# A change to a kernel

A Trainium2 kernel in raw Bass for eight cores. Each change is traced through the code before it is run; then its result is given, and at the end why.

## The inputs

From the reference program:

~~~python
kernel_name = 'mk_flamingo_gated_d1_seqx_r4_c58f4e'
~~~

The reference program's inputs, by name, type and shape, before any split over the cores:

~~~text
x: float32 [4, 1024, 256]
ctx_1024: float32 [4, 77, 256]
mask_BxS2_ff1: float32 [4, 77]
g_xattn: float32 [1]
g_ffn: float32 [1]
L0_xattn_wq: float32 [256, 256]
L0_xattn_wk: float32 [256, 256]
L0_xattn_wv: float32 [256, 256]
L0_xattn_ln_gamma: float32 [256]
L0_xattn_ln_beta: float32 [256]
L0_xattn_dense_w: float32 [256, 256]
L0_xattn_dense_b: float32 [256]
L0_ffn_wqkv: float32 [2, 256, 1536]
L0_ffn_q_scale: float32 [2, 64]
L0_ffn_k_scale: float32 [2, 64]
L0_ffn_wo: float32 [2, 512, 256]
L0_ffn_ln_g: float32 [2, 256]
L0_ffn_ln_b: float32 [2, 256]
L0_ffn_w1: float32 [2, 256, 1364]
L0_ffn_b1: float32 [2, 1364]
L0_ffn_w2: float32 [2, 682, 256]
L0_ffn_b2: float32 [2, 256]
~~~

## The kernel

This version passes the check below. Parts that the changes do not touch are left out, as marked.

~~~python
from contextlib import ExitStack
import numpy as np
import concourse.bass as bass
from concourse import mybir
from concourse.alu_op_type import AluOpType as ALU
ACT = mybir.ActivationFunctionType
AX = mybir.AxisListType
F32 = mybir.dt.float32
BF16 = mybir.dt.bfloat16
F32R = mybir.dt.float32r
P = 128
D = 256
# ... lines 13 to 32 left out
T = 6
# ... lines 34 to 42 left out
W1_PIECES = 4
# ... lines 44 to 79 left out
def program(nc, ctx_in, x_seq, x_own, xw_in, dw, rows_in, cols_in, kv_rows_in, wqkv, wo, w1, w2,
            tables_in, masks_in, blocks_in, ident_in, out):
    ctx = ExitStack()
    with ctx:
# ... lines 84 to 180 left out
        NORM_TILES = {"lnx": (XG, NXG), "lnq": (XG, NXG), "lno": (YG, NYG), "lnf": (YG, NYG)}
# ... lines 182 to 193 left out
        consts_set, vp_ones, column_zeroed, tanh_done, folded, tab_ready = sems(
            "consts_set vp_ones column_zeroed tanh_done folded tab_ready")
# ... lines 196 to 200 left out
        st_done, mv_done, ve_done, rs_done, std_inverted, normed = (
            {t: sem(f"{t}_{w}") for t in of}
            for w, of in (("stats", NORM_TILES), ("moments", NORM_TILES), ("var", NORM_TILES), ("rstd", ("lnq", "lno", "lnf")),
                          ("std_inverted", ("lnq", "lnf")), ("normed", ("lnq",))))
# ... lines 205 to 209 left out
        hT_ps, hT_ready, hTlo_ready, v_proj, k_proj, q_proj, v_ready = sems(
            "hT_ps hT_ready hTlo_ready v_proj k_proj q_proj v_ready")
        k_squared, k_summed, k_clipped, k_inverted = sems("k_squared k_summed k_clipped k_inverted")
        q_squared, q_summed, q_clipped, q_inverted = sems("q_squared q_summed q_clipped q_inverted")
        q_prod, khat_ready, k_prod, qT_ps, kT_ps, q_hi, q_lo, k_hi, k_lo = sems(
            "q_prod khat_ready k_prod qT_ps kT_ps q_hi q_lo k_hi k_lo")
# ... lines 216 to 230 left out
        def kv_before(l, t):
            return t if l == 0 else T + t - 1
        def q_before(l, t):
            return l * OWN + t - 1
# ... lines 235 to 279 left out
        def _(sp):
# ... lines 281 to 309 left out
            def load_shifted(l, t):
                half = slice(P, D)
# ... lines 312 to 339 left out
        def _(pool):
# ... lines 341 to 345 left out
            def inverse_std(t, k, done):
                pool.wait_ge(ve_done[t], k + 1)
                pool.tensor_tensor(rs_of[t, k][:, :], ve_of[t, k][:, :], minus_half[:, 0:NORM_TILES[t][0]], ALU.pow)\
                    .then_inc(done, 1)
            def rstd_and_shift(t, k):
                inverse_std(t, k, std_inverted[t])
                pool.wait_ge(std_inverted[t], k + 1)
                pool.tensor_tensor(nm_of[t, k][:, :], nm_of[t, k][:, :], rs_of[t, k][:, :], ALU.mult)\
                    .then_inc(rs_done[t], 1)
            pool.wait_ge(ctx_var, 1)
            pool.tensor_tensor(crs[:, :], cve[:, :], minus_half[0:CTX, 0:2], ALU.pow).then_inc(ctx_rstd, 1)
            rstd_and_shift("lnq", 0)
            rstd_and_shift("lnq", 1)
            rstd_and_shift("lnq", 2)
            rstd_and_shift("lnq", 3)
# ... lines 361 to 365 left out
            def scale_tables(l, tiles, done):
                pool.wait_ge((d_tab, d_tab1)[l], 16)
                pool.wait_ge(folded, 1)
                for i in range(2):
                    part = tab[:, l, tiles, i, :, :]
                    scale = row("qk_scale", HD, (l * 2 + i) * HD).unsqueeze(1).unsqueeze(1)
                    ins = pool.tensor_tensor(part, part, scale.to_broadcast((P, tiles.stop - tiles.start, 2, HD)), ALU.mult)
                ins.then_inc(done, 1)
# ... lines 374 to 381 left out
            scale_tables(0, slice(0, 2), tab_ready)
            split_attn(0, (2,))
            inverse_std("lno", 0, rs_done["lno"])
            add_beta((2, 3))
            inverse_std("lnf", 0, std_inverted["lnf"])
            pool.wait_ge(std_inverted["lnf"], 1)
            pool.wait_ge(d_cols, 16)
            pool.tensor_tensor(rs_of["lnf", 0][:, 0:1], rs_of["lnf", 0][:, 0:1], col("halo"), ALU.mult).then_inc(halo_normed, 1)
            pool.wait_ge(halo_normed, 1)
            pool.tensor_tensor(nm_of["lnf", 0][:, :], nm_of["lnf", 0][:, :], rs_of["lnf", 0][:, :], ALU.mult)\
                .then_inc(rs_done["lnf"], 1)
            inverse_std("lno", 1, rs_done["lno"])
            add_beta((4, 5))
            def invert_norms(t, n, half, clipped, inverted):
                c = slice(half * H, half * H + H)
                pool.wait_ge(clipped, n + 1)
                pool.tensor_tensor(rn[:, t % 2, c], ssum[:, n % 2, c], minus_half[:, 0:H], ALU.pow).then_inc(inverted, 1)
            def invert_k(l, t):
                invert_norms(t, kv_before(l, t), 0, k_clipped, k_inverted)
            def invert_q(l, t):
                invert_norms(t, q_before(l, t), 1, q_clipped, q_inverted)
            def rotate_keys(l, t):
                n = kv_before(l, t)
                pool.wait_ge(khat_ready, n + 1)
                pool.wait_ge(kT_ps, n)
                src = khat[:, :].rearrange("p (h d) -> p h d", h=H)
                pool.tensor_tensor(rot[:, 1, 0, :].rearrange("p (h d) -> p h d", h=H), src,
                                   tab[:, l, t:t + 1, 1, 0, :].to_broadcast((P, H, HD)), ALU.mult)
                dst = rot[:, 1, 1, :].rearrange("p (h a e) -> p h a e", h=H, a=2)
                src = khat[:, :].rearrange("p (h a e) -> p h a e", h=H, a=2)
                for a in range(2):
                    ins = pool.tensor_tensor(
                        dst[:, :, 1 - a, :], src[:, :, a, :],
                        tab[:, l, t:t + 1, 1, 1, a * 32:a * 32 + 32].to_broadcast((P, H, 32)), ALU.mult)
                ins.then_inc(k_prod, 1)
            def split_w1(l, piece, pieces):
                width = DC * 2 * HID // pieces
                part = slice(piece * width, (piece + 1) * width)
                pool.wait_ge(d_ffn_w, (l + 1) * 16 * 3)
                pool.tensor_tensor(w1_hi[:, part], w1_flat[:, part], ones[:, 0:1].to_broadcast((P, width)), ALU.mult)\
                    .then_inc(w1_rounded, 1)
                pool.wait_ge(w1_rounded, l * pieces + piece + 1)
                pool.tensor_tensor(w1_lo[:, part], w1_flat[:, part], f32(w1_hi[:, part]), ALU.subtract)\
                    .then_inc(w1_split, 1)
            def split_w2(l):
                parts = ((slice(0, MC), slice(0, NM - 1)), (slice(0, MW[-1]), slice(NM - 1, NM)))
# ... lines 428 to 435 left out
                                       ALU.subtract).then_inc(w2_split, 1)
            def group_rstd(l, g):
                n = len(GROUPS[g])
                pool.wait_ge(ffn_var, l * NG + g + 1)
                pool.tensor_tensor(frs[:, 0:n], fve[:, 0:n], minus_half[:, 0:n], ALU.pow).then_inc(ffn_rstd, 1)
            def split_hnT(l, g):
                pool.wait_ge(hnT_hi, (l * NG + g) * DC + 1)
                pool.tensor_tensor(hnTl[:, 0, 0:group_width(g)], hnT[:, 0, 0:group_width(g)],
                                   f32(hnTh[:, 0, 0:group_width(g)]), ALU.subtract).then_inc(hnT_lo0, 1)
            def add_b2(l, g):
                for t in GROUPS[g]:
                    pool.wait_ge(hn_ready, q_before(l, t) + 1)
                    if t + 1 < T:
                        pool.wait_ge(d_shifted[t + 1], (l + 1) * 48)
                    pool.tensor_tensor(state[:, t, :], state[:, t, :], row("b2", D, l * D), ALU.add).then_inc(b2_added, 1)
            def split_hid(l, g):
                width = len(GROUPS[g]) * P
                for m in range(NM):
                    pool.wait_ge(hid_hi, (l * NG + g) * NM + m + 1)
                    pool.tensor_tensor(hidl[0:MW[m], m, 0:width], hid[0:MW[m], m, 0:width],
                                       f32(hidh[0:MW[m], m, 0:width]), ALU.subtract).then_inc(hid_lo, 1)
            invert_k(0, 0)
            invert_k(0, 1)
            rstd_and_shift("lnf", 1)
            pool.wait_ge(ones_set, 1)
            for l in range(LAYERS):
# ... lines 462 to 485 stand in the diff
                split_hnT(l, 0)
                add_b2(l, 0)
                split_hid(l, 0)
                group_rstd(l, 1)
                split_hnT(l, 1)
                if l + 1 < LAYERS:
                    split_attn(l + 1, (2,))
                    split_hid(l, 1)
                    add_b2(l, 1)
                else:
                    add_b2(l, 1)
                    split_hid(l, 1)
        @block.scalar
        def _(act):
            def copy_ctxT():
                act.wait_ge(ctxT_ps, 1)
                act.activation(ctxT[:, :, 0:CTX], ps[6][:, 0:D].rearrange("p (c t) -> p c t", c=DC)[:, :, 0:CTX],
                               ACT.Copy).then_inc(ctxT_ready, 1)
            def normalise(t, k, src, dst):
                for j in range(NORM_TILES[t][0]):
                    act.wait_ge(rs_done[t], k + 1)
                    act.activation(dst(j), src(j), ACT.Identity, bias=nm_of[t, k][:, j:j + 1],
                                   scale=rs_of[t, k][:, j:j + 1]).then_inc(normed[t], 1)
            def x_in(k):
                act.wait_ge(xT_ps, k + 1)
                act.activation(xT_all[:, :, k * XG * P:(k + 1) * XG * P], xT_bank(k)[:, :].rearrange("p (c t) -> p c t", c=DC),
# ... lines 512 to 553 left out
            def inner_input(k):
                for j in range(YG):
                    t = k * YG + j
                    act.wait_ge(rs_done["lnf"], k + 1)
                    ins = act.activation(state[:, t, :], x1[:, t, :], ACT.Identity, bias=nm_of["lnf", k][:, j:j + 1],
                                         scale=rs_of["lnf", k][:, j:j + 1])
                    ins.then_inc(x_ready, 1)
            def copy_hT(l, t):
                act.wait_ge(hT_ps, kv_before(l, t) + 1)
                act.activation(xT[:, 0, :, 1 + t * P:1 + (t + 1) * P], hT_bank(t)[:, 0:D].rearrange("p (c t) -> p c t", c=DC),
                               ACT.Copy).then_inc(hT_ready, 1)
            def square_k(l, t):
                n = kv_before(l, t)
                act.wait_ge(k_summed, n)
                act.wait_ge(k_proj, n + 1)
                act.activation(sq[:, 0, :], k_bank(t)[:, :], ACT.Square).then_inc(k_squared, 1)
# ... lines 570 to 574 left out
            def copy_v(l, t):
                act.wait_ge(v_proj, kv_before(l, t) + 1)
                act.activation(values[:, value_slot(l, t), :], v_bank(t)[:, :], ACT.Copy).then_inc(v_ready, 1)
            def round_q(l, t):
                act.wait_ge(qT_ps, q_before(l, t) + 1)
                act.activation(qS[:, 0, :, :], ps[4][:, :].rearrange("p (h t) -> p h t", h=HP), ACT.Copy).then_inc(q_hi, 1)
            def round_k(l, t):
                act.wait_ge(kT_ps, kv_before(l, t) + 1)
                act.activation(kH[:, :, t, :], kT_bank(t)[:, :].rearrange("p (h t) -> p h t", h=HP), ACT.Copy)\
                   .then_inc(k_hi, 1)
            def exps(l, t, a):
                n = q_before(l, t)
                for i in range(4):
                    h = head_of(a, i)
                    act.wait_ge(maxed, 8 * n + 4 * a + i + 1)
                    act.activation(probs[:, a, i, :], probs[:, a, i, :], ACT.Exp, scale=-1.0,
                                   bias=minus_max[:, t % 2, h:h + 1], accum_out=lsum[:, t % 2, h:h + 1]).then_inc(exped, 1)
            def copy_pT(l, t, a):
                n = q_before(l, t)
                act.wait_ge(pT_ps, 2 * n + a + 1)
                act.wait_ge(pv_done, 2 * n)
                for i in range(2):
                    ins = act.activation(pT[:, a, 2 * i:2 * i + 2, :, :],
                                         ps[2 * a + i][:, :].rearrange("p (h b q) -> p h b q", h=2, b=2), ACT.Copy)
                ins.then_inc((pTA_ready, pTB_ready)[a], 1)
            def copy_o(l, t):
                n = q_before(l, t)
                act.wait_ge(pv_done, 2 * n + 2)
# ... lines 603 to 612 stand in the diff
                square_q(l, t + 1)
                if t + 2 < T:
# ... lines 615 to 624 stand in the diff
                    act.wait_ge(hnT_ps, (l * NG + g) * DC + (DC if g == 0 else c + 1))
                    act.activation(hnT[:, c, 0:group_width(g)], hnT_bank(g, c), ACT.Identity,
                                   bias=col("ln", l * 2 * DC + DC + c), scale=col("ln", l * 2 * DC + c)).then_inc(hnT_ready, 1)
            def gelu(l, g, m):
                act.wait_ge(expanded, (l * NG + g) * 2 * NM + 2 * m + (2 if g == 0 else 1))
                act.wait_ge(hid_ready, (l * NG + g) * NM + (m - 1 if m else 0))
                act.activation(gel[0:MW[m], m % 2, 0:group_width(g)], hidden_bank(g, m, 0)[0:MW[m]], ACT.Gelu,
                               bias=col("b1", l * 2 * NM + NM + m, parts=MW[m])).then_inc(gelu_ready, 1)
            act.preload_act_table_set("natural_log_exp_and_others")
            inner_input(0)
            copy_hT(0, 0)
            copy_hT(0, 1)
            square_k(0, 0)
            square_k(0, 1)
            square_q(0, 1)
            round_q(0, 1)
            inner_input(1)
            copy_v(0, 0)
            copy_v(0, 1)
# ... lines 644 to 650 stand in the diff
                    square_k(l, 1)
                    copy_v(l, 1)
# ... lines 653 to 662 stand in the diff
                copy_pT(l, T - 1, 0)
                copy_pT(l, T - 1, 1)
                act.preload_act_table_set("gelu_and_others")
                act.wait_ge(pv_done, 2 * q_before(l, T - 1) + 1)
                gelu(l, 0, 0)
                copy_o(l, T - 1)
                for m in range(1, NM):
                    gelu(l, 0, m)
                if l + 1 < LAYERS:
                    round_attn(l + 1)
                copy_hnT(l, 1)
                for m in range(NM):
                    gelu(l, 1, m)
                    if l + 1 < LAYERS:
                        if m == 2:
                            copy_hT(l + 1, 1)
                        if m == 3:
                            round_output(l + 1)
                        if m == 4:
                            copy_hT(l + 1, 2)
        @block.tensor
        def _(pe):
            def mean_of_weights():
                pe.wait_ge(d_xw, 16)
                pe.wait_ge(means_set, 1)
                for c in range(DC):
                    mm = pe.matmul(ps[7][:, 0:D], mean_w[:, :], xw[:, c, 0:D], start=(c == 0), stop=(c == DC - 1))
# ... lines 690 to 780 left out
            attend(0)
            transposes_q(3)
            attend(1)
            attend(2)
            attend(3)
            set_dense_b(0)
            set_dense_b(1)
            pe.wait_ge(att_ready, XG * 3)
            set_dense_b(2)
            transposes_att()
            dense()
            def transpose_h(l, t, after, count):
                pe.wait_ge(x_ready, inputs_ready(l, t))
                if count:
                    pe.wait_ge(after, count)
                for c in range(DC):
                    mm = pe.transpose(hT_bank(t)[:, c * P:(c + 1) * P], state[:, t, c * P:(c + 1) * P], ident[:, :])
                mm.then_inc(hT_ps, 1)
            def project(l, t, i, bank, done):
                pe.wait_ge(hTlo_ready, kv_before(l, t) + 1)
                for c in range(DC):
                    at = t * P + 1 - c
                    for n, (a, b) in enumerate(HALF_SPLIT):
                        mm = pe.matmul(bank[:, :], xT[:, a, c, at:at + P], wqkv_s[b][:, c, i * INNER:(i + 1) * INNER],
                                       start=(c == n == 0), stop=(c == DC - 1 and n == 2))
                mm.then_inc(done, 1)
# ... lines 807 to 812 stand in the diff
            def transpose_rotated(l, i, bank, done):
                for hp in range(HP):
                    for a in range(2):
                        mm = pe.matmul(bank[:, hp * P:(hp + 1) * P], rot[:, i, a, hp * P:(hp + 1) * P],
                                       ident[:, :], start=(a == 0), stop=(a == 1), is_transpose=True)
                mm.then_inc(done, 1)
            def transpose_q(l, t):
                pe.wait_ge(q_prod, q_before(l, t) + 1)
                pe.wait_ge(q_squared, q_before(l, t) + 1)
                transpose_rotated(l, 0, ps[4], qT_ps)
            def transpose_k(l, t):
                pe.wait_ge(k_prod, kv_before(l, t) + 1)
                transpose_rotated(l, 1, kT_bank(t), kT_ps)
            def score(l, t, a):
                n = q_before(l, t)
                pe.wait_ge((pTA_ready, pTB_ready)[a], n)
                if a == 0:
                    pe.wait_ge(q_hi, n + 1)
                    pe.wait_ge(q_lo, n + 1)
                    pe.wait_ge(k_hi, kv_before(l, t) + 1)
                    pe.wait_ge(k_lo, kv_before(l, t) + 1)
                for j in range(2):
                    for part, (b, keys) in enumerate(((0, kH), (1, kH), (0, kL))):
                        for i in range(2):
                            own = slice(HD * i, HD * i + HD)
                            mm = pe.matmul(score_of(a, 2 * i + j), qS[own, b, 2 * a + j, :],
# ... lines 839 to 850 left out
            def weigh(l, t, a):
                n = q_before(l, t)
                pe.wait_ge((pTA_ready, pTB_ready)[a], n + 1)
                pe.wait_ge(o_copied, n)
                if a == 0 and l == 0 and t == 1:
                    pe.wait_ge(y_centred, T)
                if a == 0:
                    pe.wait_ge(v_ready, kv_before(l, t) + 1)
                for j in range(2):
                    hp = 2 * a + j
                    for b in range(2):
                        for half in range(2):
                            h = 2 * hp + half
                            mm = pe.matmul(ps[7][half * HD:(half + 1) * HD, hp * P:(hp + 1) * P],
                                           values[:, value_slot(l, t - 1 + b), h * HD:(h + 1) * HD],
                                           pT[:, a, 2 * half + j, b, :], start=(b == 0), stop=(b == 1))
                mm.then_inc(pv_done, 1)
            def spread_linv(l, t):
                pe.wait_ge(linv_wide_ready, q_before(l, t) + 1)
                for hp in range(HP):
                    mm = pe.transpose(linv_bank(t)[:, hp * P:(hp + 1) * P],
                                      linv_wide[:, hp * P:(hp + 1) * P], ident[:, :])
                mm.then_inc(linv_spread, 1)
            def project_out(l, t):
                pe.wait_ge(attn_lo_pool, 4 + 2 * l)
                pe.wait_ge(oTlo_ready, q_before(l, t) + 1)
                for hp in range(HP):
                    for n, (a, b) in enumerate(HALF_SPLIT):
                        mm = pe.matmul(ps[6][:, 0:D], oT[:, a, hp, :], wo_s[b][:, hp, :],
# ... lines 880 to 892 stand in the diff
                transpose_p(l, t, 0)
                transpose_p(l, t, 1)
                if t > 1:
# ... lines 896 to 911 stand in the diff
                for c in range(DC):
                    for j, t in enumerate(GROUPS[g]):
                        pe.wait_ge(hn_ready, q_before(l, t) + 1)
                        mm = pe.transpose(hnT_bank(g, c)[:, j * P:(j + 1) * P], hn[:, j, c * P:(c + 1) * P], ident[:, :])
                    mm.then_inc(hnT_ps, 1)
            def expand(l, g, m):
                base = l * NG + g
                if g:
                    pe.wait_ge(hid_ready, base * NM + (m - 1 if m else 0))
                for part, off in ((0, HID), (1, 0)):
                    bank = hidden_bank(g, m, part)
                    for c in range(DC):
                        pe.wait_ge((hnT_lo0, hnT_lo1)[c], base + 1)
                        w = slice(off + m * MC, off + m * MC + MW[m])
                        for n, (i, j) in enumerate(HALF_SPLIT):
                            mm = pe.matmul(bank[0:MW[m]], w1_s[i][:, c, w], (hnTh, hnTl)[j][:, c, 0:group_width(g)],
                                           start=(c == n == 0), stop=(c == DC - 1 and n == 2))
                    mm.then_inc(expanded, 1)
            def contract(l, g, j):
                t = GROUPS[g][j]
                for m in range(NM):
                    pe.wait_ge(hid_lo, (l * NG + g) * NM + m + 1)
                    for k, (a, b) in enumerate(HALF_SPLIT):
                        mm = pe.matmul(output_bank(t), (hidh, hidl)[a][0:MW[m], m, j * P:(j + 1) * P],
                                       w2_s[b][0:MW[m], m, :], start=(m == k == 0), stop=(m == NM - 1 and k == 2))
                mm.then_inc(contracted, 1)
            transpose_h(0, 0, None, 0)
            transpose_h(0, 1, None, 0)
            pe.wait_ge(attn_lo_pool, 1)
            project_k(0, 0)
            project_k(0, 1)
            pe.wait_ge(attn_lo_pool, 2)
            project_q(0, 1)
            pe.wait_ge(attn_lo_pool, 3)
            project_v(0, 0)
            transpose_q(0, 1)
            transpose_k(0, 0)
# ... lines 949 to 964 stand in the diff
                expand(l, 0, 0)
                transpose_p(l, t, 0)
                pe.wait_ge(on_ready, q_before(l, t - 1) + 1)
                expand(l, 0, 1)
                transpose_p(l, t, 1)
                project_out(l, t - 1)
                weigh(l, t, 0)
                weigh(l, t, 1)
                expand(l, 0, 2)
                pe.wait_ge(hid_ready, l * NG * NM + 1)
                spread_linv(l, t)
                expand(l, 0, 3)
                pe.wait_ge(x_attn, q_before(l, t))
                project_out(l, t)
                expand(l, 0, 4)
                expand(l, 0, 5)
                pe.wait_ge(w2_split, (l + 1) * 2)
                contract(l, 0, 0)
                transpose_hn(l, 1)
                pe.wait_ge(x_attn, q_before(l, t) + 1)
                contract(l, 0, 1)
                more = l + 1 < LAYERS
                for m in range(NM):
                    expand(l, 1, m)
                    if more and m == 2:
                        transpose_h(l + 1, 1, x_ready, inputs_ready(l + 1, 2))
                    if more and m == 4:
                        transpose_h(l + 1, 2, hTlo_ready, kv_before(l + 1, 1) + 1)
                if more:
                    pe.wait_ge(attn_lo, 2 * (l + 1))
                    pe.wait_ge(attn_lo_pool, 4 + 2 * l + 1)
                    project_k(l + 1, 1)
                    project_q(l + 1, 1)
                pe.wait_ge(*((x_ready, inputs_ready(l + 1, 1)) if more else (summed_out, 1)))
                contract(l, 1, 0)
                if more:
                    pe.wait_ge(hTlo_ready, kv_before(l + 1, 2) + 1)
                    project_v(l + 1, 1)
                contract(l, 1, 1)
                if more:
                    transpose_q(l + 1, 1)
# ... lines 1006 to 1013 stand in the diff
            dve.memset(mean_w[:, :], 1.0 / D).then_inc(means_set, 1)
            dve.memset(ones[:, :], 1.0).then_inc(ones_set, 1)
            dve.memset(vp[:, :, P:KVC], 1.0).then_inc(vp_ones, 1)
            def moments(t, k, src):
                n = NORM_TILES[t][0]
                for j in range(n):
                    dve.bn_stats(st_of[t, k][:, j, :], src(j)).then_inc(st_done[t], 1)
                dve.wait_ge(st_done[t], n * (k + 1))
                for j in range(n):
                    dve.bn_aggr(mv_of[t, k][:, j, :], st_of[t, k][:, j, :]).then_inc(mv_done[t], 1)
                dve.wait_ge(mv_done[t], n * (k + 1))
            def stats(t, k, src, eps):
                moments(t, k, src)
                dve.tensor_scalar(nm_of[t, k][:, :], mv_of[t, k][:, :, 0], -1.0, None, ALU.mult)
                dve.tensor_scalar(ve_of[t, k][:, :], mv_of[t, k][:, :, 1], eps, None, ALU.add).then_inc(ve_done[t], 1)
            def centre_weights():
                dve.wait_ge(weights_mean, 1)
                dve.tensor_tensor(wq_c[:, :, :], xw[:, :, 0:D], ps[7][:, 0:D].unsqueeze(1).to_broadcast((P, DC, D)),
                                  ALU.subtract).then_inc(wq_centred, 1)
            def x_stats(k):
                dve.wait_ge(d_xq[k], 32)
                moments("lnx", k, lambda j: xq[:, XG * k + j, :])
                dve.tensor_scalar(ve_of["lnx", k][:, :], mv_of["lnx", k][:, :, 1], EPS5, EPS6, ALU.add, ALU.mult)\
                   .then_inc(ve_done["lnx"], 1)
            def q_stats(k):
                dve.wait_ge(queries_ps, k + 1)
# ... lines 1040 to 1100 left out
            def y_stats(k):
                dve.wait_ge(dense_done, (k + 1) * YG)
                stats("lno", k, lambda j: y_bank(k * YG + j), EPS6)
            def centre(k):
                for j in range(YG):
                    t = k * YG + j
                    dve.scalar_tensor_tensor(out=x1[:, t, :], in0=y_bank(t), scalar=mv_of["lno", k][:, j, 0:1], in1=gT[:, :],
                                             op0=ALU.subtract, op1=ALU.mult).then_inc(y_centred, 1)
            def residual(k):
                dve.wait_ge(beta_added, (k + 1) * YG)
                dve.wait_ge(rs_done["lno"], k + 1)
                dve.wait_ge(y_centred, (k + 1) * YG)
                for j in range(YG):
                    t = k * YG + j
                    dve.scalar_tensor_tensor(out=x1[:, t, :], in0=x1[:, t, :], scalar=rs_of["lno", k][:, j:j + 1],
                                             in1=state[:, t, :], op0=ALU.mult, op1=ALU.add).then_inc(x1_ready, 1)
                dve.wait_ge(x1_ready, (k + 1) * YG)
                stats("lnf", k, lambda j: x1[:, k * YG + j, :], EPS5)
            def scale_tables():
                dve.wait_ge(d_tab, 16)
                for i in range(2):
                    scale = row("qk_scale", HD, i * HD).unsqueeze(1)
                    for a in range(2):
                        ins = dve.tensor_tensor(tab[:, 0, :, i, a, :], tab[:, 0, :, i, a, :],
                                                scale.to_broadcast((P, T, HD)), ALU.mult)
                ins.then_inc(tab_ready, 1)
# ... lines 1127 to 1152 left out
            def split_hT(l, t):
                n = kv_before(l, t)
                dve.wait_ge(hT_ready, n + 1)
                part = slice(1 + t * P, 1 + (t + 1) * P)
                dve.tensor_tensor(xT[:, 1, :, part], hT_bank(t)[:, 0:D].rearrange("p (c t) -> p c t", c=DC),
                                  f32(xT[:, 0, :, part]), ALU.subtract).then_inc(hTlo_ready, 1)
            def split_oT(l, t):
                n = q_before(l, t)
                dve.wait_ge(on_ready, n + 1)
                dve.tensor_copy(oT[:, 0, :, :], onorm[:, :, :]).then_inc(oT_ready, 1)
                dve.wait_ge(oT_ready, n + 1)
                dve.tensor_tensor(oT[:, 1, :, :], onorm[:, :, :], f32(oT[:, 0, :, :]), ALU.subtract).then_inc(oTlo_ready, 1)
            def sum_squares(l, n, half, squared, summed, clipped):
                c = slice(half * H, half * H + H)
# ... lines 1167 to 1174 left out
            def sum_k(l, t):
                sum_squares(l, kv_before(l, t), 0, k_squared, k_summed, k_clipped)
# ... lines 1177 to 1188 left out
            def rotate_queries(l, t):
                n = q_before(l, t)
                dve.wait_ge(*((tab1_ready, 1) if l else (tab_ready, min(t, 2))))
                dve.wait_ge(q_proj, n + 1)
                dve.wait_ge(qT_ps, n)
                rotate(l, t, 0, ps[4][:, :], q_prod)
            def rotate_keys(l, t):
                dve.wait_ge(khat_ready, kv_before(l, t) + 1)
                dve.wait_ge(kT_ps, kv_before(l, t))
                rotate(l, t, 1, khat[:, :], k_prod)
            def normalise_keys(l, t):
                n = kv_before(l, t)
                dve.wait_ge(k_inverted, n + 1)
                dve.wait_ge(k_prod, n)
                dve.tensor_tensor(khat[:, :].rearrange("p (h d) -> p h d", h=H),
                                  k_bank(t)[:, :].rearrange("p (h d) -> p h d", h=H),
                                  rn[:, t % 2, 0:H].unsqueeze(2).to_broadcast((P, H, HD)), ALU.mult).then_inc(khat_ready, 1)
            def split_q(l, t):
                dve.wait_ge(q_hi, q_before(l, t) + 1)
                dve.tensor_tensor(qS[:, 1, :, :], ps[4][:, :].rearrange("p (h t) -> p h t", h=HP), f32(qS[:, 0, :, :]),
                                  ALU.subtract).then_inc(q_lo, 1)
            def split_k(l, t):
                dve.wait_ge(k_hi, kv_before(l, t) + 1)
                dve.tensor_tensor(kL[:, :, t, :], kT_bank(t)[:, :].rearrange("p (h t) -> p h t", h=HP), f32(kH[:, :, t, :]),
                                  ALU.subtract).then_inc(k_lo, 1)
# ... lines 1214 to 1224 left out
            def add_to_state(l, t):
                dve.wait_ge(wo_done, q_before(l, t) + 1)
                dve.tensor_tensor(state[:, t, :], ps[6][:, 0:D], state[:, t, :], ALU.add).then_inc(x_attn, 1)
            def invert_sums(l, t):
                n = q_before(l, t)
                dve.wait_ge(exped, 8 * n + 8)
                dve.reciprocal(linv[:, :], lsum[:, t % 2, :]).then_inc(linv_ready, 1)
                dve.wait_ge(linv_ready, n + 1)
                dve.wait_ge(linv_spread, n)
                dve.tensor_copy(linv_wide[:, :].rearrange("p (h d) -> p h d", h=H),
                                linv[:, :].unsqueeze(2).to_broadcast((P, H, HD))).then_inc(linv_wide_ready, 1)
            def normalise_o(l, t):
                n = q_before(l, t)
                dve.wait_ge(linv_spread, n + 1)
                dve.wait_ge(o_copied, n + 1)
                dve.tensor_tensor(onorm[:, :, :], oraw[:, :, :],
                                  linv_bank(t)[:, :].rearrange("p (h t) -> p h t", h=HP), ALU.mult).then_inc(on_ready, 1)
            def tile_stats(l, g, which):
                dve.wait_ge(ffn_rstd, l * NG + g)
                for j in which:
                    t = GROUPS[g][j]
                    dve.wait_ge(x_attn, q_before(l, t) + 1)
                    dve.bn_stats(fst[:, j, 0, :], state[:, t, 0:P]).then_inc(ffn_stats, 1)
                    dve.wait_ge(d_shifted[t], (l + 1) * 48)
                    dve.bn_stats(fst[:, j, 1, :], shifted[:, t, :]).then_inc(ffn_stats, 1)
            def group_var(l, g):
                n, before = len(GROUPS[g]), q_before(l, GROUPS[g][0])
                dve.wait_ge(ffn_stats, 2 * (before + n))
                for j in range(n):
                    dve.bn_aggr(fmv[:, j, :], fst[:, j, :, :]).then_inc(ffn_moments, 1)
                dve.wait_ge(ffn_moments, before + n)
                dve.tensor_scalar(fve[:, 0:n], fmv[:, 0:n, 1], EPS5, None, ALU.add).then_inc(ffn_var, 1)
            def group_apply(l, g):
                base = l * NG + g
                dve.wait_ge(ffn_rstd, base + 1)
                dve.wait_ge(hnT_ps, base * DC)
                for j, t in enumerate(GROUPS[g]):
                    dve.tensor_scalar(hn[:, j, 0:P], state[:, t, 0:P], fmv[:, j, 0:1], frs[:, j:j + 1],
                                      ALU.subtract, ALU.mult)
# ... lines 1264 to 1296 stand in the diff
                    dve.wait_ge(hnT_ready, (l * NG + g) * DC + c + 1)
                    dve.tensor_copy(hnTh[:, c, 0:width], hnT[:, c, 0:width]).then_inc(hnT_hi, 1)
                dve.wait_ge(hnT_hi, (l * NG + g + 1) * DC)
                dve.tensor_tensor(hnTl[:, 1, 0:width], hnT[:, 1, 0:width], f32(hnTh[:, 1, 0:width]), ALU.subtract)\
                   .then_inc(hnT_lo1, 1)
            def gate(l, g, m):
                base, width = l * NG + g, group_width(g)
                dve.wait_ge(gelu_ready, base * NM + m + 1)
                dve.wait_ge(expanded, base * 2 * NM + 2 * m + 2)
                dve.wait_ge(contracted, q_before(l, GROUPS[g][0]))
                dve.scalar_tensor_tensor(out=hid[0:MW[m], m, 0:width], in0=hidden_bank(g, m, 1)[0:MW[m]],
                                         scalar=col("b1", l * 2 * NM + m, parts=MW[m]), in1=gel[0:MW[m], m % 2, 0:width],
                                         op0=ALU.add, op1=ALU.mult).then_inc(hid_ready, 1)
                dve.wait_ge(hid_ready, base * NM + m + 1)
                dve.tensor_copy(hidh[0:MW[m], m, 0:width], hid[0:MW[m], m, 0:width]).then_inc(hid_hi, 1)
            def add_output(l, t):
                n = q_before(l, t)
                if l + 1 < LAYERS:
                    dve.wait_ge(b2_added, n + 1)
                    dve.wait_ge(contracted, n + 1)
                    dve.tensor_tensor(state[:, t, :], output_bank(t), state[:, t, :], ALU.add).then_inc(x_ready, 1)
                else:
                    dve.wait_ge(x1_gated, t)
                    dve.wait_ge(contracted, n + 1)
                    dve.scalar_tensor_tensor(out=x1[:, t, :], in0=output_bank(t), scalar=tanh_g[:, 1:2],
                                             in1=x1[:, t, :], op0=ALU.mult, op1=ALU.add).then_inc(summed_out, 1)
            def gate_state(l, t):
# ... lines 1324 to 1329 left out
                dve.tensor_tensor(lo, loaded, f32(hi), ALU.subtract).then_inc(attn_lo, 1)
            y_stats(0)
            centre(0)
            residual(0)
            y_stats(1)
            centre(1)
            dve.wait_ge(column_zeroed, 1)
            split_hT(0, 0)
            split_hT(0, 1)
            residual(1)
            sum_k(0, 0)
            sum_k(0, 1)
            rotate_queries(0, 1)
            normalise_keys(0, 0)
            rotate_keys(0, 0)
            normalise_keys(0, 1)
            rotate_keys(0, 1)
            sum_q(0, 1)
            split_q(0, 1)
            split_k(0, 0)
            split_hT(0, 2)
            split_k(0, 1)
            for l in range(LAYERS):
                last = l + 1 == LAYERS
                for t in range(1, T - 1):
                    step(l, t)
# ... lines 1356 to 1364 stand in the diff
                normalise_o(l, t)
                split_oT(l, t)
                gate(l, 0, 1)
                gate(l, 0, 2)
                add_to_state(l, t)
                tile_stats(l, 1, (0, 1))
                gate(l, 0, 3)
                gate(l, 0, 4)
                gate(l, 0, 5)
                tile_stats(l, 1, (2,))
                group_var(l, 1)
                group_apply(l, 1)
                if last:
                    for t in GROUPS[0]:
                        gate_state(l, t)
                round_hnT(l, 1)
                for t in GROUPS[0]:
                    add_output(l, t)
                if not last:
                    split_attn(l + 1, 0)
                    split_attn(l + 1, 1)
                for m in range(NM):
                    gate(l, 1, m)
                    if last and m == 2:
                        for t in GROUPS[1]:
                            gate_state(l, t)
# ... lines 1391 to 1398 left out
                else:
                    sum_k(l + 1, 1)
                    normalise_keys(l + 1, 1)
                    rotate_queries(l + 1, 1)
# ... lines 1403 to 1459 left out
~~~

## The check

Each version is built for the chip and then run in the instruction-level simulator with its race detector on. The run must end, and the outputs must be finite and agree with the reference within bounds. A version can fail by a data race, a semaphore race, a deadlock, NaN or inf, wrong values, a read of memory that it has not written, or a refusal by the build. The simulator fills memory that was never written with NaN and refuses most reads of bytes that still belong to an earlier tile.

## Change 1, to the kernel above

~~~diff
--- before.py
+++ after.py
@@ -462,24 +462,24 @@
                 if l:
                     pool.wait_ge(tab1_ready, 1)
                 for t in range(1, T):
+                    if t > 1 or l:
+                        invert_k(l, t)
+                        rotate_keys(l, t)
+                        if l == 0 and t == 2:
+                            inverse_std("lno", 2, rs_done["lno"])
+                            rstd_and_shift("lnf", 2)
                     if t == T - 1:
                         group_rstd(l, 0)
-                    if t > 1 or l:
-                        invert_k(l, t)
-                        if l == 0 and t == 2:
-                            rstd_and_shift("lnf", 2)
-                        rotate_keys(l, t)
+                    if t in (2, 3):
+                        split_w1(l, 2 * t - 4, W1_PIECES)
                     invert_q(l, t)
-                    if t == 1:
-                        if l == 0:
-                            scale_tables(0, slice(2, T), tab_ready)
-                            inverse_std("lno", 2, rs_done["lno"])
+                    if l == 0 and t == 1:
+                        scale_tables(0, slice(2, T), tab_ready)
                     if t == 2:
                         split_attn(l, (3,))
                     if t == T - 1 and l + 1 < LAYERS:
                         scale_tables(l + 1, slice(0, T), tab1_ready)
                     if t in (2, 3):
-                        split_w1(l, 2 * t - 4, W1_PIECES)
                         split_w1(l, 2 * t - 3, W1_PIECES)
                     if t == 4:
                         split_w2(l)
@@ -603,10 +603,8 @@
                 act.wait_ge(on_ready, n)
                 act.activation(oraw[:, :, :], ps[7][:, :].rearrange("p (h t) -> p h t", h=HP), ACT.Copy).then_inc(o_copied, 1)
             def step(l, t):
-                if t > 1:
-                    copy_o(l, t - 1)
                 exps(l, t, 0)
-                square_k(l, t + 1)
+                copy_v(l, t + 1)
                 exps(l, t, 1)
                 copy_pT(l, t, 0)
                 copy_pT(l, t, 1)
@@ -615,10 +613,9 @@
                     copy_hT(l, t + 2)
                 round_q(l, t + 1)
                 round_k(l, t + 1)
+                copy_o(l, t)
                 if t + 2 < T:
-                    copy_v(l, t + 2)
-                if l == 0 and t == 1:
-                    inner_input(2)
+                    square_k(l, t + 2)
             def copy_hnT(l, g):
                 act.wait_ge(expanded, (l * NG + g) * 2 * NM)
                 for c in range(DC):
@@ -644,7 +641,7 @@
             round_k(0, 0)
             copy_hT(0, 2)
             round_k(0, 1)
-            copy_v(0, 2)
+            square_k(0, 2)
             for l in range(LAYERS):
                 if l:
                     act.preload_act_table_set("natural_log_exp_and_others")
@@ -653,10 +650,9 @@
                     square_q(l, 1)
                     round_q(l, 1)
                     round_k(l, 1)
-                    copy_v(l, 2)
+                    square_k(l, 2)
                 for t in range(1, T - 1):
                     step(l, t)
-                copy_o(l, T - 2)
                 copy_hnT(l, 0)
                 exps(l, T - 1, 0)
                 exps(l, T - 1, 1)
@@ -807,6 +803,9 @@
             def project_q(l, t):
                 project(l, t, 0, ps[4], q_proj)
             def project_k(l, t):
+                if t > 1 or l:
+                    pe.wait_ge(k_hi, kv_before(l, t))
+                    pe.wait_ge(k_lo, kv_before(l, t))
                 project(l, t, 1, k_bank(t), k_proj)
             def project_v(l, t):
                 project(l, t, 2, v_bank(t), v_proj)
@@ -880,13 +879,9 @@
                                        start=(hp == n == 0), stop=(hp == HP - 1 and n == 2))
                 mm.then_inc(wo_done, 1)
             def step(l, t):
-                if t > 1:
-                    pe.wait_ge(q_hi, q_before(l, t) + 1)
-                    pe.wait_ge(q_lo, q_before(l, t) + 1)
-                    spread_linv(l, t - 1)
                 score(l, t, 0)
                 score(l, t, 1)
-                project_k(l, t + 1)
+                project_v(l, t + 1)
                 if t > 1:
                     pe.wait_ge(on_ready, q_before(l, t - 1) + 1)
                 project_q(l, t + 1)
@@ -896,16 +891,19 @@
                     pe.wait_ge(v_ready, kv_before(l, t + 1) + 1)
                     project_out(l, t - 1)
                 weigh(l, t, 0)
+                transpose_q(l, t + 1)
                 if t + 2 < T:
                     if t > 1:
                         transpose_h(l, t + 2, x_attn, q_before(l, t))
                     else:
                         transpose_h(l, t + 2, v_ready, kv_before(l, t + 1) + 1)
-                transpose_q(l, t + 1)
                 transpose_k(l, t + 1)
                 weigh(l, t, 1)
+                pe.wait_ge(q_hi, q_before(l, t + 1) + 1)
+                pe.wait_ge(q_lo, q_before(l, t + 1) + 1)
+                spread_linv(l, t)
                 if t + 2 < T:
-                    project_v(l, t + 2)
+                    project_k(l, t + 2)
             def transpose_hn(l, g):
                 if g:
                     pe.wait_ge(hid_ready, (l * NG + g - 1) * NM + 2)
@@ -949,16 +947,13 @@
             project_v(0, 1)
             transpose_h(0, 2, v_ready, kv_before(0, 1) + 1)
             transpose_k(0, 1)
-            project_v(0, 2)
+            project_k(0, 2)
             for l in range(LAYERS):
                 for t in range(1, T - 1):
                     step(l, t)
                 t = T - 1
                 pe.wait_ge(x_attn, q_before(l, t - 1))
                 transpose_hn(l, 0)
-                pe.wait_ge(q_hi, q_before(l, t) + 1)
-                pe.wait_ge(q_lo, q_before(l, t) + 1)
-                spread_linv(l, t - 1)
                 score(l, t, 0)
                 score(l, t, 1)
                 pe.wait_ge(w1_split, (l + 1) * W1_PIECES)
@@ -1006,8 +1001,7 @@
                     transpose_k(l + 1, 1)
                 contract(l, 1, 2)
                 if more:
-                    pe.wait_ge(v_ready, kv_before(l + 1, 1) + 1)
-                    project_v(l + 1, 2)
+                    project_k(l + 1, 2)
                     pe.wait_ge(x_ready, inputs_ready(l + 1, T - 1))
         @block.vector
         def _(dve):
@@ -1264,33 +1258,30 @@
                     dve.tensor_scalar(hn[:, j, P:D], shifted[:, t, :], fmv[:, j, 0:1], frs[:, j:j + 1],
                                       ALU.subtract, ALU.mult).then_inc(hn_ready, 1)
             def step(l, t):
+                sum_k(l, t + 1)
                 row_max(l, t, 0)
-                if t > 1:
-                    normalise_o(l, t - 1)
+                normalise_keys(l, t + 1)
                 row_max(l, t, 1)
+                rotate_queries(l, t + 1)
                 if l == 0 and t == 1:
                     y_stats(2)
                     centre(2)
+                    residual(2)
+                if t > 1:
+                    add_to_state(l, t - 1)
                 if t == T - 2:
                     tile_stats(l, 0, (0, 1))
                     group_var(l, 0)
-                sum_k(l, t + 1)
-                if t > 1:
-                    split_oT(l, t - 1)
-                if l == 0 and t == 1:
-                    residual(2)
-                normalise_keys(l, t + 1)
-                rotate_queries(l, t + 1)
-                if t > 1:
-                    add_to_state(l, t - 1)
+                invert_sums(l, t)
                 sum_q(l, t + 1)
                 if t == T - 2:
                     group_apply(l, 0)
                 if t + 2 < T:
                     split_hT(l, t + 2)
-                invert_sums(l, t)
                 split_q(l, t + 1)
                 split_k(l, t + 1)
+                normalise_o(l, t)
+                split_oT(l, t)
             def round_hnT(l, g):
                 width = len(GROUPS[g]) * P
                 for c in range(DC):
@@ -1356,9 +1347,7 @@
                 t = T - 1
                 round_hnT(l, 0)
                 row_max(l, t, 0)
-                normalise_o(l, t - 1)
                 row_max(l, t, 1)
-                split_oT(l, t - 1)
                 add_to_state(l, t - 1)
                 invert_sums(l, t)
                 gate(l, 0, 0)
~~~

### Trace

1. Hunks in order.
 - Pool loop: `invert_k`/`rotate_keys` move before `group_rstd`. `inverse_std("lno", 2, ...)` moves from t=1 to t=2, and one `split_w1` piece moves earlier (rs_done, k_inverted, k_prod, w1_rounded).
 - ScalarE step, first part: `copy_o(l, t - 1)` leaves the head, and `square_k(l, t + 1)` becomes `copy_v(l, t + 1)`.
 - ScalarE step, second part: `copy_o(l, t)` and `square_k(l, t + 2)` enter, `copy_v(l, t + 2)` leaves, and the two lines `if l == 0 and t == 1:` / `inner_input(2)` leave.
 - ScalarE prologue and layer head: `copy_v` of tile 2 becomes `square_k` of tile 2. The trailing `copy_o(l, T - 2)` goes.
 - TensorE `project_k`: new waits on k_hi and k_lo.
 - TensorE step: `project_v` and `project_k` swap places, `spread_linv` moves to the end of the same step, and `transpose_q` moves before `transpose_h`.
 - TensorE prologue and layer ends: `project_k(..., 2)` replaces `project_v(..., 2)`. The late `spread_linv` and one v_ready wait go.
 - VectorE step: reordered, with `normalise_o(l, t)` and `split_oT(l, t)` now in their own step. The tail of the layer loses both.

2. Prologue, layer 0. TensorE `project_k(0, 2)` waits for k_hi and k_lo >= kv_before(0,2) = 2 and hTlo_ready >= 3. Is any of these behind the projection? ScalarE issues `round_k(0, 0)`, `copy_hT(0, 2)`, `round_k(0, 1)` before `square_k(0, 2)`. VectorE issues `split_k(0, 0)`, `split_hT(0, 2)`, `split_k(0, 1)` before its loop. TensorE has already issued `transpose_h(0, 2, ...)` and `transpose_k(0, 1)`. All are met, and `square_k(0, 2)` then sees k_proj = 3 and k_summed = 2.

3. VectorE step (0,1) against Pool. `sum_k(0, 2)` comes first, so Pool's `invert_k(0, 2)` can pass k_clipped >= 3. `normalise_keys(0, 2)` wants k_inverted >= 3 and k_prod >= 2; Pool supplies the first after its t=1 work and `rotate_keys(0, 1)` in the prologue supplies the second. `rotate_queries(0, 2)` wants tab_ready >= 2, q_proj >= 2 and qT_ps >= 1. Pool's `scale_tables(0, slice(2, T), tab_ready)` is still at t=1, ahead of `invert_k(0, 2)`.

4. Does moving `inverse_std("lno", 2, ...)` create a cycle with `residual(2)`? `residual(2)` waits rs_done["lno"] >= 3. Pool gives this after `rotate_keys(0, 2)`, which needs khat_ready >= 3 from `normalise_keys(0, 2)`. That call stands before `residual(2)` on VectorE, and `y_stats(2)`, which raises ve_done, stands before it too. Pool's `rstd_and_shift("lnf", 2)` follows and waits for the stats made inside `residual(2)`. No cycle arises here, and rs_done["lnf"] reaches 3.

5. End of step (0,1). TensorE waits q_hi and q_lo >= 2, then `spread_linv(0, 1)` waits linv_wide_ready >= 1. ScalarE reaches `round_q(0, 2)` and `round_k(0, 2)` before `copy_o(0, 1)`. VectorE has `invert_sums` and `split_q` before `normalise_o`. `copy_o` wants pv_done >= 2, and both `weigh` calls precede `spread_linv`. `project_k(0, 3)` wants k_lo >= 3 from `split_k(0, 2)`, which sits before `normalise_o`. Its hTlo_ready >= 4 comes from `split_hT(0, 3)`, earlier still. The first step therefore finishes on its printed waits.

6. Removed `inner_input(2)`: what did it write and increment? It does `state[:, t, :]` from `x1[:, t, :]` for `t = k * YG + j`, with `ins.then_inc(x_ready, 1)`. The three groups k = 0, 1, 2 appear in `y_stats(0)`, `y_stats(1)`, `y_stats(2)`. `add_beta((2, 3))` and `add_beta((4, 5))`, with T = 6, give YG = 2. So k=2 makes the layer input for tiles 4 and 5 and raises x_ready from 4 to 6.

7. Is it called anywhere else now? The ScalarE stream has `inner_input(0)` and `inner_input(1)`. The prologue hunk, the layer head and the step are fully covered by printed lines and hunks. The hunk headers shift by -2 and then -3, as the counted lines do, so no unshown insertion exists between them. Nothing added in any hunk calls it. The only other printed x_ready increment is `add_output` under `l + 1 < LAYERS`, at the end of layer 0, which is behind all of layer 0's steps.

8. First reader: `transpose_h(l, t + 2, x_attn, q_before(l, t))` in TensorE step (0,2), that is `transpose_h(0, 4, x_attn, 1)`. It begins with `pe.wait_ge(x_ready, inputs_ready(l, t))`. The body of `inputs_ready` is left out. Tile 4 is the fifth tile written, so a count that guards it must be at least 5, while x_ready holds 4.

9. Can any later work raise x_ready past 4? `add_output(0, t)` follows every VectorE step of layer 0 and waits `contracted`, which TensorE raises only after its own steps. TensorE's queue is in program order for matmuls, so it stands at step (0,2). VectorE then stops in step (0,2) at `split_hT(0, 4)`, whose hT_ready >= 5 needs ScalarE's `copy_hT(0, 4)`. That in turn waits hT_ps >= 5, raised only by the blocked transpose. Pool soon waits on VectorE as well. No engine can release another.

10. Reaching step (0,2). `score(0, 2, ...)` takes q_lo >= 2 and k_lo >= 3. `project_v(0, 3)` takes hTlo_ready >= 4. `project_q(0, 3)` takes on_ready >= 1 from `normalise_o(0, 1)`, already issued by VectorE. `project_out(0, 1)` takes oTlo_ready >= 1 from `split_oT(0, 1)`, and `transpose_q(0, 3)` takes q_prod and q_squared from `rotate_queries(0, 3)` and `square_q(0, 3)`. Neither of these two needs tile 4, so the stream arrives at the blocked wait.

11. Other places. `copy_o(l, t)` in the same step reads ps[7] after pv_done, and the next `weigh` waits o_copied, so that buffer stays ordered. The removed v_ready wait before the layer-end projection is matched by `project_k(l + 1, 2)`, which uses a K bank and has its own k_hi and k_lo waits. The bank maps are left out, so no bank conflict is asserted.

12. Weighing. The missing producer for tiles 4 and 5 holds on every schedule and is met in step (0,2), long before any output. If `inputs_ready` were loose enough to pass with 4, un-normalised state would be transposed instead and give wrong values. A guard count of 5 or 6 is what the name and the passing order require, so the forecast is that the kernel will stop with TensorE waiting on x_ready.

Verdict before the run: it deadlocks (chance of passing: 3 in 100).

### Result

The version deadlocked.

~~~text
DeadlockException: Deadlock detected!
simulate(): machine quiescent with 12 timeline(s) still parked — deadlock:
  Core 0: DVE waits for ACT, ACT waits for PE, PE waits for DVE.
  Core 0: DVE is stuck at I-3957 (TensorTensor, kernel.py:1151): hT_ready (Sem195) is 4 and must be >= 5. ACT I-763 (Activation, kernel.py:563) would add 1, but ACT is stuck at it; 6 more instructions would add to it.
  Core 0: ACT is stuck at I-763 (Activation, kernel.py:563): hT_ps (Sem194) is 4 and must be >= 5. PE I-1684 (Matmult, kernel.py:793) would add 1, but comes 2 instructions after I-1682, where PE is stuck; 6 more instructions would add to it.
  Core 0: PE is stuck at I-1682 (EventSemaphore, just before kernel.py:793): x_ready (Sem189) is 4 and must be >= 5. DVE I-4219 (TensorTensor, kernel.py:1308) would add 1, but comes 172 instructions after I-3957, where DVE is stuck; 4 more instruction
~~~

## Trying a fix

Steps 6 to 9 found this: PE waits for x_ready (Sem189) >= 5 with 4 present, because `inner_input(2)` is gone. ACT's hT_ps and DVE's hT_ready, both 4 against 5, follow. The call must return to ScalarE before `copy_hT(0, 4)`, once, in layer 0.

~~~diff
--- before.py
+++ after.py
@@ -617,4 +617,6 @@
                 if t + 2 < T:
                     square_k(l, t + 2)
+                if l == 0 and t == 1:
+                    inner_input(2)
             def copy_hnT(l, g):
                 act.wait_ge(expanded, (l * NG + g) * 2 * NM)
~~~

The restored call at the end of ScalarE step (0,1) raises x_ready to 6 before `copy_hT(0, 4)`. It waits for rs_done["lnf"] >= 3, which Pool gives after `rotate_keys(0, 2)` and the stats of `residual(2)`; neither needs ScalarE work behind the call, so no new cycle is seen. The risk is a second fault hidden so far: a bank or buffer conflict among the reordered projections, whose maps are left out, in the later steps or layers. Chance of passing: 86 in 100.

The patched version passed the check.

The pass confirms that the lost call was the fault, and the check found no second one behind it; the patched version was not run on a chip. The patch cures the fault: it restores the writes of tiles 4 and 5 together with their counts, adds no other wait, and gives up no part of the reordering. The call could also stand at the head of step (0,2) on ScalarE, which is the same point of its stream.

## Why change 1 failed

The rule comes from the code and the message: a wait needs enough increments that are not ordered behind it. Before the change, ScalarE made the third call at the end of its step (0,1), ahead of its own `copy_hT(0, 4)` and with nothing of TensorE's step (0,2) needed first.

A chip would be harmed too: the debugging page of the Trainium skill lists unsatisfiable semaphore waits as a cause of hangs.

The trace in hindsight. The forecast was right. Steps 6 to 9 decided it, and they hold.

Step 8 had `inputs_ready` left out and inferred "at least 5" from the tile order; the message confirms 5. Step 6 inferred YG = 2 from `add_beta` and T = 6, which agrees with x_ready at 4 after two calls. Step 12's alternative of a loose guard is ruled out. Steps 3 to 5, and the reordering in general, agree with the patched version, which keeps all of it and adds only the lost call.

To carry over. When a change reorders per-step calls across engine queues, match each removed call with its new place; for one with none, count what it still owed its semaphore against the next wait on it.
